# A change to a kernel

A Trainium2 kernel in raw Bass. Each change is traced through the code before it is run; then its result is given, and at the end why.

## The inputs

From the reference program:

~~~python
kernel_name = 'mk_vit_tower_cls_d2_tok_img1024_r4_97586e'
~~~

The reference program's inputs, by name, type and shape:

~~~text
x: float32 [8, 256, 256, 1]
cls_tok: float32 [1, 1, 256]
L0_tok_Wa: float32 [1024, 1]
L0_tok_ba: float32 [1]
L0_tok_Wd1: float32 [3072, 3]
L0_tok_bd1: float32 [3]
L0_tok_Wd2: float32 [12288, 3]
L0_tok_bd2: float32 [3]
L0_tok_Wd3: float32 [49152, 3]
L0_tok_bd3: float32 [3]
L0_attn_Wq: float32 [256, 256]
L0_attn_bq: float32 [256]
L0_attn_Wk: float32 [256, 256]
L0_attn_bk: float32 [256]
L0_attn_Wv: float32 [256, 256]
L0_attn_bv: float32 [256]
L0_attn_Wo: float32 [256, 256]
L0_attn_bo: float32 [256]
L0_ffn_wg: float32 [256, 8]
L0_ffn_W1: float32 [8, 256, 1024]
L0_ffn_b1: float32 [8, 1024]
L0_ffn_W2: float32 [8, 1024, 256]
L0_ffn_b2: float32 [8, 256]
L1_attn_Wq: float32 [256, 512]
L1_attn_Wkv: float32 [256, 1024]
L1_attn_Wo: float32 [512, 256]
L1_attn_bo: float32 [256]
L1_attn_rel_emb: float32 [32, 8]
L1_ffn_w1: float32 [256, 1024]
L1_ffn_b1: float32 [1024]
L1_ffn_w2: float32 [1024, 256]
L1_ffn_b2: float32 [256]
~~~

## The kernel

This version passes the check below. Parts that the changes do not touch are left out, as marked.

~~~python
from contextlib import ExitStack
import numpy as np
import concourse.bass as bass
from concourse import mybir
ALU = mybir.AluOpType
ACT = mybir.ActivationFunctionType
AX = mybir.AxisListType
F32 = mybir.dt.float32
F32R = mybir.dt.float32r
I32 = mybir.dt.int32
U32 = mybir.dt.uint32
P = 128
B = 8
ROWS = 256
D = 256
# ... lines 16 to 18 left out
TPB = ROWS // P
NT = B * TPB
# ... lines 21 to 29 left out
MR = -(-CAP // MT)
SLOTS = E * CAP
FAR = 1 << 20
H1 = 8
HD1 = 64
INNER = H1 * HD1
KI = INNER // P
# ... lines 37 to 40 left out
MATS = {}
def _columns(spec):
    at = 0
# ... lines 44 to 50 left out
def _shape_constants():
    f = np.float32
    m = np.zeros((P, N_MATS), f)
    def put(name, a):
        at, n = MATS[name]
# ... lines 56 to 74 left out
    after = np.zeros((P, B, B))
# ... lines 76 to 81 left out
    before = np.zeros((B, NT, E))
# ... lines 83 to 112 left out
def vit_tower_kernel(nc, dram, out):
    ctx = ExitStack()
    with ctx:
        def sem(name):
            return ctx.enter_context(nc.semaphore(name))
        def sb(name, shape, dt=F32, scope=ctx):
            return scope.enter_context(nc.sbuf_tensor(name, shape, dt))
# ... lines 120 to 123 left out
        bank = [ctx.enter_context(nc.psum_tensor(f"bank{i}", [P, 512], F32)) for i in range(3)]
        kvbank = ctx.enter_context(nc.psum_tensor("kvbank", [P, 2, 512], F32))
        bank += [ctx.enter_context(nc.psum_tensor(f"bank{i}", [P, 512], F32)) for i in range(3, 6)]
        mats = sb("mats", [P, N_MATS])
        def mat(name, parts=P):
            at, n = MATS[name]
            return mats[0:parts, at:at + n]
        ident, ones = mat("ident"), mat("ones")
        hrow = sb("hrow", [P, NT, D])
        hcls = sb("hcls", [B, D])
# ... lines 134 to 149 left out
        bias_rev = nc.dram_tensor("bias_rev", [H1, 2 * ROWS], F32, kind="Internal").ap()
# ... lines 151 to 166 left out
        def high(engine, x, to):
            return (engine.copy if engine is nc.scalar else engine.tensor_copy)(to, x)
        def low_part(engine, x, of, to):
            return engine.tensor_tensor(to, x, of.bitcast(F32), ALU.subtract)
# ... lines 171 to 414 left out
                    ins = nc.tensor.transpose(bank[3][:, B * k:B * k + B], xc0[:, P * k:P * k + P], mat("ident", B)[:, 0:B])
# ... lines 416 to 448 left out
        scope = ExitStack()
# ... lines 450 to 486 left out
        with nc.Block() as block:
            @block.sync
            def _(sp):
# ... lines 490 to 497 left out
                for t in range(TPB):
                    n, at = 1 + P * (t + 1), (1 + P) * t
                    rows = bass.AP(tensor=bias_rev.tensor, offset=ROWS - P * t - P, ap=[[1, P], [2 * ROWS, H1], [1, n]])
# ... lines 501 to 555 left out
            def _(dve):
# ... lines 557 to 567 left out
                def norm0(b, slot):
                    for t in range(TPB):
                        at = bass.ds(b * TPB + t, 1)
# ... lines 571 to 577 left out
                def rotate(b, slot, first):
# ... lines 579 to 581 left out
                    for m in range(KD):
                        cols = slice(ROWS * m, ROWS * m + ROWS)
# ... lines 584 to 594 left out
                def residual(b, slot):
# ... lines 596 to 610 left out
                    for t in range(TPB):
                        at = bass.ds(b * TPB + t, 1)
# ... lines 613 to 619 left out
                def image(b, slot, first, last):
# ... lines 621 to 627 left out
                    nc.vector.tensor_tensor(vtkm[:, :, :], bank[3][:, 0:D].rearrange("p (g n) -> p g n", g=KD),
                                            mat("blocks").rearrange("p (g n) -> p g n", g=KD), ALU.mult).then_inc(s["vtk_ready"], 1)
# ... lines 630 to 636 left out
            def _(act):
                def evac_xt(b, slot, early):
# ... lines 639 to 641 left out
                    nc.scalar.copy(xt0[slot][:, :, :], bank[0][:, :].rearrange("p (k n) -> p k n", k=KD)).then_inc(s["xt_ready"], 1)
                def evac_expert_rows(b):
                    act.wait_ge(s["x1t_ps"], b + 2)
                    nc.scalar.copy(x1t[:, :, :], bank[0][:, :].rearrange("p (k n) -> p k n", k=KD)).then_inc(s["x1t_ready"], 1)
                    act.wait_ge(s["lg_ps"], b + 1)
                    nc.scalar.copy(logits[:, tiles(b), :], bank[0][:, 0:TPB * E].rearrange("p (t e) -> p t e", t=TPB)).then_inc(s["lg_done"], 1)
                evac_xt(0, 0, True)
                act.wait_ge(s["nh"], 2)
                def image(b, slot, first, last):
# ... lines 651 to 655 left out
                    nc.scalar.copy(gs[:, :, :], bank[4][:, :].rearrange("p (g n) -> p g n", g=KD)).then_inc(s["g_ready"], 1)
# ... lines 657 to 659 left out
                    nc.scalar.copy(clsrow[0:1, bass.ds(b, 1), :].rearrange("p o d -> p (o d)"), bank[3][0:1, D:2 * D]).then_inc(s["cls_copied"], 1)
# ... lines 661 to 663 left out
            def _(pe):
# ... lines 665 to 671 left out
                nc.tensor.matmul(bank[1][0:H1, :], emb[:, :], hot[:, :], start=True, stop=True).then_inc(bias["brev_ps"], 1)
# ... lines 673 to 767 left out
        with nc.Block() as block:
# ... lines 769 to 788 left out
            def _(dve):
                dve.wait_ge(s["cls_in"], 16 * B)
                dve.wait_ge(s["hcb"], 1)
                nc.vector.tensor_tensor(hcls[:, :], clsatt[:, :], hcb[:, :], ALU.add).then_inc(s["hcls"], 1)
                dve.wait_ge(s["hcls"], 1)
                nc.vector.bn_stats(statc[:, :], hcls[:, :]).then_inc(s["stat"], 1)
# ... lines 795 to 799 left out
                nc.vector.tensor_scalar(xcls[:, :], hcls[:, :], mvc[:, 0:1], rstdc[:, 0:1], ALU.subtract, ALU.mult).then_inc(s["xcls"], 1)
# ... lines 801 to 808 left out
                nc.vector.tensor_tensor(wt2[:, :, :], oh[:, :, :], mat("order").rearrange("p (t e) -> p t e", e=E), ALU.mult).then_inc(s["oh_w"], 1)
# ... lines 810 to 814 left out
                nc.vector.tensor_tensor(ohcm[:, :, :], rep(oh[0:B, NT, :], 1, NT), mat("before", B).rearrange("p (t e) -> p t e", e=E), ALU.mult).then_inc(s["cls_m"], 1)
# ... lines 816 to 824 left out
                nc.vector.tensor_tensor(wt2[:, :, :], rk[:, :, :], oh[:, :, :], ALU.mult).then_inc(s["step"], 1)
# ... lines 826 to 828 left out
                nc.vector.tensor_tensor(rk[:, :, :], rk[:, :, :], oh[:, :, :], ALU.mult).then_inc(s["step"], 1)
# ... lines 830 to 833 left out
                nc.vector.tensor_scalar(mx, valid, -float(FAR), float(FAR), ALU.mult, ALU.add).then_inc(s["step"], 1)
# ... lines 835 to 840 left out
                nc.vector.tensor_tensor(back_pairs[:, :, 1, :], by_tile(prob), by_tile(valid), ALU.mult).then_inc(s["idx"], 1)
                nc.vector.tensor_scalar(back_cls[:, 0:1].bitcast(U32), slot[0:B, NT:NTC], float(SLOTS - 1), 0.0, ALU.min, ALU.max).then_inc(s["idx"], 1)
                nc.vector.tensor_tensor(back_cls[:, 1:2], prob[0:B, NT:NTC], valid[0:B, NT:NTC], ALU.mult).then_inc(s["idx"], 1)
                dve.wait_ge(w1_high, 1)
                low_part(nc.vector, w1[:, :, :], w1h[0][:, :, :], w1l[0][:, :, :]).then_inc(w1_low, 1)
                dve.wait_ge(w2_high, 1)
                low_part(nc.vector, w2[:, :, :], w2h[0][:, :, :], w2l[0][:, :, :]).then_inc(w2_low, 1)
            @block.scalar
            def _(act):
                for h in range(H1):
                    act.wait_ge(bias["flip_ps"], h + 1)
                    nc.scalar.copy(toeplitz[:, h, :], bank[4 + h % 2][:, 0:SCOLS]).then_inc(bias["flip_out"], 1)
                act.wait_ge(s["xct_ps"], 1)
                nc.scalar.copy(x1ct[:, :, :], bank[0][:, 0:KD * B].rearrange("p (k b) -> p k b", k=KD)).then_inc(s["xct"], 1)
                act.wait_ge(s["lg_ps"], 1)
                nc.scalar.copy(logits[0:B, NT, :], bank[1][0:B, 0:E]).then_inc(s["lg"], 1)
# ... lines 857 to 859 left out
                high(nc.scalar, w1[:, :, :], w1h[0][:, :, :]).then_inc(w1_high, 1)
                act.wait_ge(w2_in, 16)
                high(nc.scalar, w2[:, :, :], w2h[0][:, :, :]).then_inc(w2_high, 1)
# ... lines 863 to 871 left out
                    ins = nc.tensor.transpose(bank[0][:, B * k:B * k + B], xcls[:, P * k:P * k + P], mat("ident", B)[:, 0:B])
# ... lines 873 to 896 left out
        hpairs, hrow = hrow, xrow
        yrow = hpairs
        in_order = sem("in_order")
        scope = ExitStack()
# ... lines 901 to 932 left out
        with nc.Block() as block:
            @block.sync
            def _(sp):
# ... lines 936 to 940 left out
                def rows_in_order():
                    with nc.allow_non_contiguous_dma(reason="a row is a kilobyte"):
                        for t in range(TPB):
                            for r in range(2):
                                some = slice(P // 2 * t, P // 2 * t + P // 2)
                                sp.dma_start(hrow[r:P:2, t:NT:TPB, :], hpairs[some, r:NT:TPB, :]).then_inc(in_order, 16)
# ... lines 947 to 972 left out
            def _(pool):
                def expert(e, slot, use, first, last):
                    if not last:
                        for w, wh, wl, w_high, w_low in ((w1, w1h, w1l, w1_high, w1_low), (w2, w2h, w2l, w2_high, w2_low)):
                            pool.wait_ge(w_high, e + 2)
                            low_part(nc.gpsimd, w[:, :, :], wh[1 - slot][:, :, :], wl[1 - slot][:, :, :]).then_inc(w_low, 1)
                    else:
                        w, parts = attn1_weights[0]
                        pool.wait_ge(l1_high, 1)
                        low_part(nc.gpsimd, w, parts[0], parts[1]).then_inc(l1_low, 1)
                per_expert(pool, expert)
            @block.vector
            def _(dve):
# ... lines 986 to 996 left out
                def expert(e, slot, use, first, last):
                    for m in range(KF + 1):
                        if m < KF:
                            dve.wait_ge(s["gelu"], e * KF + m + 1)
                            high(nc.vector, hraw[:, m % RING, :], hth[:, m, :]).then_inc(s["hth"], 1)
                        if m:
                            dve.wait_ge(s["hth"], e * KF + m)
                            low_part(nc.vector, hraw[:, (m - 1) % RING, :], hth[:, m - 1, :], htl[:, m - 1, :]).then_inc(s["htl"], 1)
                    if not last:
                        rows_low(e + 1)
                    else:
                        for i in (1, 2):
                            w, parts = attn1_weights[i]
                            dve.wait_ge(l1_high, i + 1)
                            low_part(nc.vector, w, parts[0], parts[1]).then_inc(l1_low, 1)
# ... lines 1012 to 1019 left out
            def _(act):
# ... lines 1021 to 1027 left out
                def expert(e, slot, use, first, last):
                    for m in range(KF):
# ... lines 1030 to 1032 left out
                        nc.scalar.activation(hraw[:, m % RING, :], kvbank[:, m % 2, 0:MT * MR], ACT.Gelu, bias=b1t[:, bass.ds(e * KF + m, 1)]).then_inc(s["gelu"], 1)
                    if not last:
                        rows_high(e + 1)
                        for w, wh, w_in, w_high in ((w1, w1h, w1_in, w1_high), (w2, w2h, w2_in, w2_high)):
                            act.wait_ge(w_in, 16 * e + 32)
                            high(nc.scalar, w[:, :, :], wh[1 - slot][:, :, :]).then_inc(w_high, 1)
                    else:
                        act.wait_ge(l1_in, 16 * 4)
                        act.wait_ge(s["y_ps"], E - 1)
                        for w, parts in attn1_weights:
                            high(nc.scalar, w, parts[0]).then_inc(l1_high, 1)
                per_expert(act, expert)
            @block.tensor
            def _(pe):
# ... lines 1047 to 1050 left out
                            ins = nc.tensor.transpose(bank[k][:, MR * t:MR * t + MR], xe[slot][:, t, P * k:P * k + P], mat("ident", MR)[:, 0:MR])
                    ins.then_inc(s["xet_ps"], 1)
                pe.wait_ge(s["b_in"], 32)
                nc.tensor.transpose(bank[5][:, 0:E * KF], b1rows[:, :], mat("ident", E * KF)[:, 0:E * KF]).then_inc(s["b1_ps"], 1)
                turn_rows(0, 0, 1)
                def expert(e, slot, use, first, last):
                    pe.wait_ge(w1_low, e + 1)
                    pe.wait_ge(s["xel"], e + 1)
                    for m in range(KF):
                        if not (first and m < 2):
                            pe.wait_ge(s["gelu"], e * KF + m - 1)
                        for k in range(KD):
                            cols = slice(P * m, P * m + P)
# ... lines 1064 to 1071 left out
                    for t in range(MT):
                        o = bank[3][0:MR, D * t:D * t + D] if t < 2 else bank[4][0:MR, 0:D]
                        rows = slice(MR * t, MR * t + MR)
# ... lines 1075 to 1105 left out
        def statistics3(dve, p):
            for t in range(TP):
                nc.vector.bn_stats(stat3[:, t, :], hrow[:, TP * p + t, :]).then_inc(f["stat"], 1)
# ... lines 1109 to 1134 left out
        def rows_high3(act, p):
            act.wait_ge(f["x_ps"], p + 1)
            for k in range(KD):
                ins = high(nc.scalar, turned3(p, k), x3h[p % 2][:, k, :])
            ins.then_inc(f["xh"], 1)
        def rows_low3(dve, p):
            dve.wait_ge(f["xh"], p + 1)
            for k in range(KD):
                ins = low_part(nc.vector, turned3(p, k), x3h[p % 2][:, k, :], x3l[p % 2][:, k, :])
            ins.then_inc(f["xl"], 1)
        gath = [sem(f"gathered{t}") for t in range(NTC)]
        scope = ExitStack()
# ... lines 1147 to 1152 left out
        varc2 = sb("varc2", [B, 1], scope=scope)
        rstdc2 = sb("rstdc2", [B, 1], scope=scope)
        xc2 = sb("xc2", [B, D], scope=scope)
# ... lines 1156 to 1168 stand in the diff
        vrow = [sb(f"vrow_{i}", [P, TPB, INNER], scope=scope) for i in range(2)]
        sx = [sb(f"sx_{i}", [P, SCOLS], scope=scope) for i in range(2)]
        low = sb("low", [P, 2, TPB], scope=scope)
# ... lines 1172 to 1178 stand in the diff
        names = ("xn2 x2t_ps x2h x2l x2c pick qk_ps even_out odd_out s_ps smax p_done inv norm pt_ps pt_even pt_odd pv "
                 "oth ot wo_ps hb h_done").split()
        s = {n: sem("b_" + n) for n in names}
# ... lines 1182 to 1188 left out
        BIAS_ROWS = (0, 32)
        turned_at = (1, 2 + P, 2 + 2 * P)
        def both(parts, *at):
            return [p[at] for p in parts]
        def unit_out(slot, u):
            kind, m = UNIT[u]
            if kind == "v":
                return vrow[slot][:, m, :], kvbank[:, u % 2, :]
            return qk[slot][:, m if kind == "q" else KI + m, :], kvbank[:, u % 2, 0:POS]
        def attended(c):
            return bank[5][:, ROWS * (c % 2):ROWS * (c % 2) + ROWS]
        with nc.Block() as block:
# ... lines 1201 to 1207 left out
            def _(pool):
                def fetch(t):
                    b, half = divmod(t, TPB)
                    at = back[:, half, 0, b:b + 1].bitcast(U32)
                    nc.gpsimd.indirect_dma_start(yrow[:, t, :], None, ybuf[:, :], bass.IndirectOffsetOnAxis(at, 0)).then_inc(gath[t], 16)
                def picked(slot, column):
                    nc.gpsimd.tensor_copy(pick[slot][:, :], column.broadcast_to([P, P])).then_inc(s["pick"], 1)
                nc.gpsimd.indirect_dma_start(xcls[:, :], None, ybuf[:, :], bass.IndirectOffsetOnAxis(back_cls[:, 0:1].bitcast(U32), 0)).then_inc(gath[NT], 16)
                for t in range(2 * TPB):
# ... lines 1217 to 1225 stand in the diff
                pool.wait_ge(g["var"], 1)
                nc.gpsimd.tensor_tensor(rstdc2[:, :], varc2[:, :], nh2[0:B, 0:1], ALU.pow).then_inc(g["rstd"], 1)
                def deviations(n, t0, t1):
                    pool.wait_ge(g["aggr"], t1)
# ... lines 1230 to 1236 stand in the diff
                    fetch(t)
                nc.gpsimd.tensor_tensor(hcb2[:, :], hcls[:, :], bo1[0:B, :], ALU.add).then_inc(g["hcb"], 1)
# ... lines 1239 to 1242 left out
                def cls_column(b, slot):
                    nc.gpsimd.tensor_copy(x2h[slot][:, :, 0:1], x2cth[:, :, bass.ds(b, 1)])
                    nc.gpsimd.tensor_copy(x2l[slot][:, :, 0:1], x2ctl[:, :, bass.ds(b, 1)]).then_inc(s["x2c"], 1)
                    picked(slot, minus[:, bass.ds(b, 1)])
                def image(b, slot, first, last):
# ... lines 1248 to 1251 left out
                    pool.wait_ge(s["xn2"], b + 1)
                    nc.gpsimd.tensor_tensor(hrow[:, tiles(b), :], hrow[:, tiles(b), :], rep(bo1[:, :], 1, TPB), ALU.add).then_inc(s["hb"], 1)
# ... lines 1254 to 1258 left out
                    if last:
# ... lines 1260 to 1270 left out
                        low_part(nc.gpsimd, w1[:, :, :], up_w[0], up_w[1]).then_inc(f["w_low"], 1)
                        deviations3(pool, 1)
                per_image(pool, image)
            @block.vector
            def _(dve):
# ... lines 1276 to 1282 stand in the diff
                    dve.wait_ge(s["x2h"], b + 1)
                    low_part(nc.vector, bank[0][:, :].rearrange("p (k n) -> p k n", k=KD), x2h[slot][:, :, 1:POS], x2l[slot][:, :, 1:POS]).then_inc(s["x2l"], 1)
# ... lines 1285 to 1288 left out
                def scores(b, c, first):
                    for i in range(2):
                        h = 2 * c + i
                        used = [] if first and c == 0 else [(s["p_done"], H1 * b + h - 1)]
                        waits_apart(dve, (s["s_ps"], H1 * b + h + 1), *used)
                        for t in range(TPB):
                            at, n = tile_at[t], 1 + P * (t + 1)
                            ins = nc.vector.tensor_tensor_reduce(sx[i][:, at:at + n], bank[1 + i][:, at:at + n], toeplitz[:, h, at:at + n],
                                                                 -0.125, 3e38, ALU.add, ALU.min, low[:, i, t:t + 1])
                        ins.then_inc(s["smax"], 1)
                def normalise(b, slot, c):
                    pair = slice(2 * c, 2 * c + 2)
                    dve.wait_ge(s["p_done"], H1 * b + 2 * c + 2)
                    nc.vector.reciprocal(inv[slot][:, :, pair], total[slot][:, :, pair]).then_inc(s["inv"], 1)
                    dve.wait_ge(s["inv"], KI * b + c + 1)
                    for h in (2 * c, 2 * c + 1):
                        for t in range(TPB):
                            keys = prob[:, h, tile_at[t] + 1:tile_at[t] + 1 + P * (t + 1)]
                            ins = nc.vector.tensor_scalar(keys, keys, inv[slot][:, t, h:h + 1], None, ALU.mult)
                        ins.then_inc(s["norm"], 1)
# ... lines 1309 to 1317 stand in the diff
                                                   ALU.add, ALU.subtract).then_inc(s["ot"], 1)
                def residual(b):
                    dve.wait_ge(s["wo_ps"], b + 1)
                    dve.wait_ge(s["hb"], b + 1)
                    nc.vector.tensor_tensor(hrow[:, tiles(b), :], bank[0][:, :].rearrange("p (t d) -> p t d", t=TPB),
                                            hrow[:, tiles(b), :], ALU.add).then_inc(s["h_done"], 1)
                def take(t):
                    dve.wait_ge(gath[t], 16)
                    nc.vector.scalar_tensor_tensor(hrow[:, t, :], yrow[:, t, :], back[:, t % TPB, 1, t // TPB:t // TPB + 1], hrow[:, t, :], ALU.mult, ALU.add).then_inc(g["h2"], 1)
                    dve.wait_ge(g["h2"], t + 1)
# ... lines 1328 to 1333 stand in the diff
                nc.vector.bn_stats(stat2[0:B, NT, :], hcls[:, :]).then_inc(g["statc"], 1)
                dve.wait_ge(g["statc"], 1)
# ... lines 1336 to 1340 left out
                nc.vector.tensor_scalar(xc2[:, :], hcls[:, :], mvc2[:, 0:1], rstdc2[:, 0:1], ALU.subtract, ALU.mult).then_inc(g["xc"], 1)
# ... lines 1342 to 1346 left out
                low_part(nc.vector, turned, x2cth[:, :, :], x2ctl[:, :, :]).then_inc(g["xctl"], 1)
                for at in (POS, 0):
                    ins = low_part(nc.vector, turned[:, :, 0:1], x2h[0][:, :, at:at + 1], x2l[0][:, :, at:at + 1])
                ins.then_inc(g["xctl"], 1)
                rows_low(0, 0)
# ... lines 1352 to 1359 stand in the diff
                normalise(0, 0, 0)
                even_unit(0, 0, 4)
# ... lines 1362 to 1364 left out
                nc.vector.tensor_tensor(hcls[:, :], bank[5][0:B, 0:D], hcb2[:, :], ALU.add).then_inc(g["hcls"], 1)
# ... lines 1366 to 1368 left out
                def beside_last(c):
                    if c == 0:
                        statistics3(dve, 0)
                        nc.vector.bn_stats(statc3[:, :], hcls[:, :]).then_inc(f["statc"], 1)
                        dve.wait_ge(f["statc"], 1)
                        nc.vector.bn_aggr(mvc3[:, :], statc3[:, :]).then_inc(f["aggrc"], 1)
                    elif c == 1:
# ... lines 1376 to 1378 left out
                        nc.vector.tensor_scalar(xc3[:, :], hcls[:, :], mvc3[:, 0:1], rstdc3[:, 0:1], ALU.subtract, ALU.mult).then_inc(f["xc"], 1)
                    elif c == 2:
                        statistics3(dve, 1)
                        rows_low3(dve, 0)
                    else:
                        normalise3(dve, 1)
                        dve.wait_ge(f["b_high"], 1)
                        lows = slice(BIAS_ROWS[1], BIAS_ROWS[1] + 1)
                        low_part(nc.vector, bias_in[lows, :], biases[lows, :], biases[lows, :]).then_inc(f["bias"], 1)
                        dve.wait_ge(f["xch"], 1)
                        low_part(nc.vector, kvbank[:, 0, 0:KD * B].rearrange("p (k b) -> p k b", k=KD), x3ch[:, :, :], x3cl[:, :, :]).then_inc(f["xcl"], 1)
                def image(b, slot, first, last):
                    for c in range(KI):
                        if c + 1 < KI:
# ... lines 1393 to 1405 stand in the diff
                        if c == 2 and not last:
                            even_unit(b + 1, 1 - slot, 0)
                        turned_even(b, c, first)
                        if c + 1 < KI:
# ... lines 1410 to 1415 stand in the diff
                                even_unit(b, slot, 8)
                        elif c == 1 and not last:
                            even_unit(b, slot, 8)
                            rows_low(b + 1, 1 - slot)
                        elif c == 2 and not last:
                            even_unit(b + 1, 1 - slot, 2)
                        elif c == 3 and not last:
# ... lines 1423 to 1432 left out
                out_low(B - 1, (B - 1) % 2, KI - 1)
                residual(B - 1)
            @block.scalar
            def _(act):
                def rows_t(b, slot):
                    act.wait_ge(s["x2t_ps"], b + 1)
                    nc.scalar.copy(x2h[slot][:, :, 1:POS], bank[0][:, :].rearrange("p (k n) -> p k n", k=KD)).then_inc(s["x2h"], 1)
                def odd_unit(b, slot, u):
                    act.wait_ge(s["qk_ps"], UNITS * b + u + 1)
                    to, of = unit_out(slot, u)
                    nc.scalar.copy(to, of).then_inc(s["odd_out"], 1)
                def exponents(b, slot, c, first):
                    for i in range(2):
                        h = 2 * c + i
                        act.wait_ge(s["smax"], H1 * b + h + 1)
                        if not first:
                            act.wait_ge(s["pt_ps"], H1 * b + h + 1 - H1)
                        for t in range(TPB):
                            at, n = tile_at[t], 1 + P * (t + 1)
                            ins = nc.scalar.activation(prob[:, h, at:at + n], sx[i][:, at:at + n], ACT.Exp, bias=low[:, i, t:t + 1],
                                                       scale=-1.0, accum_out=total[slot][:, t, h:h + 1])
                        ins.then_inc(s["p_done"], 1)
# ... lines 1455 to 1463 stand in the diff
                act.wait_ge(g["xct_ps"], 1)
                turned = bank[1][:, 0:KD * B].rearrange("p (k b) -> p k b", k=KD)
                high(nc.scalar, turned, x2cth[:, :, :]).then_inc(g["xct"], 1)
                for at in (POS, 0):
                    ins = high(nc.scalar, turned[:, :, 0:1], x2h[0][:, :, at:at + 1])
                ins.then_inc(g["xct"], 1)
                rows_t(0, 0)
                odd_unit(0, 0, 1)
# ... lines 1472 to 1478 stand in the diff
                exponents(0, 0, 0, True)
# ... lines 1480 to 1489 stand in the diff
                            exponents(b + 1, 1 - slot, 0, False)
                        if c == 0:
                            odd_unit(b, slot, 5)
# ... lines 1493 to 1498 stand in the diff
                                odd_unit(b, slot, 9)
                        elif c == 1 and not last:
                            odd_unit(b, slot, 9)
                            rows_t(b + 1, 1 - slot)
                        if last and c in (1, 2):
                            act.wait_ge(w1_in, 16 * (E + 1))
                            high(nc.scalar, w1[:, c - 1, :], up_w[0][:, c - 1, :]).then_inc(f["w_high"], 1)
                        if last and c == 2:
                            rows_high3(act, 0)
                        if last and c == 3:
                            act.wait_ge(f["xc_ps"], 1)
                            high(nc.scalar, kvbank[:, 0, 0:KD * B].rearrange("p (k b) -> p k b", k=KD), x3ch[:, :, :]).then_inc(f["xch"], 1)
                per_image(act, image)
                out_high(B - 1, (B - 1) % 2, KI - 1)
            @block.tensor
            def _(pe):
                def turn_rows(b, slot):
# ... lines 1516 to 1522 stand in the diff
                    if not (first and u < 2):
                        pe.wait_ge(s["odd_out" if u % 2 else "even_out"], HALF * b + u // 2)
                    x = (x2h[slot], x2l[slot])
                    if kind == "v":
                        pe.wait_ge(s["pick"], b + 1)
                        at = 1 + P * m
# ... lines 1529 to 1536 stand in the diff
                            ins = product(kvbank[:, u % 2, 0:EVEN], w, both(x, slice(0, P), k, slice(0, EVEN)), k == 0, k == KD - 1)
                    ins.then_inc(s["qk_ps"], 1)
                def scores(b, slot, c, first):
                    pe.wait_ge(s["even_out"], HALF * b + QK_OUT[c])
                    pe.wait_ge(s["odd_out"], HALF * b + QK_OUT[c])
                    if not (first and c == 0):
                        pe.wait_ge(s["smax"], H1 * b + 2 * c)
                    for t in range(TPB):
                        at, n = tile_at[t], 1 + P * (t + 1)
                        for i in range(2):
                            rows = slice(HD1 * i, HD1 * i + HD1)
                            ins = nc.tensor.matmul(bank[1 + i][:, at:at + n], qk[slot][rows, c, 1 + P * t:1 + P * t + P],
                                                   qk[slot][rows, KI + c, 0:n], start=True, stop=True)
                            if t == TPB - 1:
                                ins.then_inc(s["s_ps"], 1)
                def turn_probs(b, c, first):
                    for i, copied in enumerate(("pt_even", "pt_odd")):
                        h = 2 * c + i
                        pe.wait_ge(s["norm"], H1 * b + h + 1)
                        if not (first and c == 0):
                            pe.wait_ge(s[copied], KI * b + c)
                        for j, at in enumerate(turned_at):
                            ins = nc.tensor.transpose(bank[3 + i][:, P * j:P * j + P], prob[:, h, at:at + P], ident)
                        ins.then_inc(s["pt_ps"], 1)
                def weighted(b, slot, c, first):
# ... lines 1562 to 1579 stand in the diff
                        for c in range(KI):
                            cols = slice(INNER // 2 * (c % 2), INNER // 2 * (c % 2) + D)
                            ins = product(bank[0][:, D * t:D * t + D], both((oth[slot], otl[slot]), slice(0, P), c, slice(P * t, P * t + P)),
                                          both(wo, slice(0, P), c // 2, cols), c == 0, c == KI - 1)
                    ins.then_inc(s["wo_ps"], 1)
                pe.wait_ge(g["xc"], 1)
                for k in range(KD):
                    ins = nc.tensor.transpose(bank[1][:, B * k:B * k + B], xc2[:, P * k:P * k + P], mat("ident", B)[:, 0:B])
# ... lines 1588 to 1595 left out
                for k in range(KD):
                    ins = product(bank[3][0:B, :], both((x2cth, x2ctl), slice(0, P), k, slice(0, B)),
                                  both(wkv, slice(0, P), k, slice(INNER, 2 * INNER)), k == 0, k == KD - 1)
# ... lines 1599 to 1602 left out
                pe.wait_ge(g["oc"], 1)
                for k in range(KI):
                    ins = nc.tensor.transpose(bank[4][:, B * k:B * k + B], oc[:, P * k:P * k + P], mat("ident", B)[:, 0:B])
                ins.then_inc(g["oct_ps"], 1)
                pe.wait_ge(g["ocl"], 1)
                unit(0, 0, 4, True)
                pe.wait_ge(g["oct"], 1)
                for k in range(KI):
                    ins = nc.tensor.matmul(bank[5][0:B, 0:D], oct_[:, k, :], wo1[:, k, :], start=(k == 0), stop=(k == KI - 1))
                ins.then_inc(g["oo_ps"], 1)
                def image(b, slot, first, last):
                    for c in range(KI):
                        if c + 1 < KI:
                            scores(b, slot, c + 1, False)
                        elif not last:
# ... lines 1618 to 1620 left out
                        elif c == 1 and not first:
                            project(b - 1, 1 - slot)
                        elif c == 2 and not last:
# ... lines 1624 to 1626 left out
                            unit(b + 1, 1 - slot, 1, False)
                        elif c == 3 and not last:
                            unit(b + 1, 1 - slot, 3, False)
# ... lines 1630 to 1635 stand in the diff
                            if last:
                                unit(b, slot, 8, False)
                                unit(b, slot, 9, False)
                        elif c == 1 and not last:
# ... lines 1640 to 1642 left out
                                pe.wait_ge(s["h_done"], b)
                            turn_rows(b + 1, 1 - slot)
                        elif c == 2 and not last:
# ... lines 1646 to 1654 stand in the diff
                            for k in range(KD):
# ... lines 1656 to 1661 stand in the diff
        scope = ExitStack()
        x3h.append(sb("x3h_1", [P, KD, W], F32R, scope=scope))
        x3l.append(sb("x3l_1", [P, KD, W], F32R, scope=scope))
# ... lines 1665 to 1699 left out
        with nc.Block() as block:
            @block.sync
            def _(sp):
                for p in range(NP):
                    for i in range(2):
                        sp.wait_ge(s["h_out"], rows_out(2 * p + i))
                        b = 2 * p + i
                        sp.dma_start(out[b, 1:POS, :].rearrange("(t p) d -> p t d", p=P), hrow[:, TPB * b:TPB * b + TPB, :]).then_inc(out_stored, 16)
                    if p == 1:
                        sp.wait_ge(s["h_out"], 5)
                        sp.dma_start(out[:, 0, :], hcls[:, :]).then_inc(out_stored, 16)
# ... lines 1711 to 1716 left out
            def _(dve):
# ... lines 1718 to 1726 left out
                def right(k):
                    dve.wait_ge(s["part"], k.done())
                    dve.wait_ge(s["gl"], k.done(2))
                    nc.vector.scalar_tensor_tensor(k.gr, k.part, -PART_ONE, k.gr, ALU.add, ALU.mult).then_inc(s["right"], 1)
                def left(k):
                    dve.wait_ge(s["part"], k.done())
                    dve.wait_ge(s["gl"], k.done(2))
                    nc.vector.scalar_tensor_tensor(k.gl, k.part, -PART_ONE - 1.0, k.gl, ALU.add, ALU.mult).then_inc(s["left"], 1)
# ... lines 1735 to 1748 left out
                def store(p, i):
                    n = 2 * p + i
                    at = TPB * n
                    dve.wait_ge(s["z"], TPB * n + TPB)
                    nc.vector.scalar_tensor_tensor(hrow[:, at:at + TPB, :], z[i][:, :, :], -ROUND, hrow[:, at:at + TPB, :], ALU.add, ALU.add).then_inc(s["h_out"], 1)
                for c in range(N_ROWS + 3):
# ... lines 1755 to 1778 left out
                    if c < N_ROWS:
# ... lines 1780 to 1788 left out
                        if c == CLS_DOWN + 3:
                            dve.wait_ge(s["zc"], 1)
                            nc.vector.scalar_tensor_tensor(hcls[:, :], zc[:, :], -ROUND, hcls[:, :], ALU.add, ALU.add).then_inc(s["h_out"], 1)
# ... lines 1792 to 1794 left out
            def _(act):
                def round_in(k):
# ... lines 1797 to 1801 left out
                    else:
                        act.wait_ge(s["h_ps"], k.c + 1)
                        nc.scalar.activation(k.hq, kvbank[:, k.c % 2, :], ACT.Identity, bias=shift[:, 2:3]).then_inc(s["hq"], 1)
# ... lines 1805 to 1836 left out
            def _(pe):
                def up(c):
                    p, m = divmod(c, KF)
                    cols = slice(P * m, P * m + P)
# ... lines 1841 to 1849 left out
                def up_cls():
                    for m in range(KF):
                        cols = slice(P * m, P * m + P)
# ... lines 1853 to 1908 left out
~~~

## The check

Each version is built for the chip and then run in the instruction-level simulator with its race detector on. The run must end, and the outputs must be finite and agree with the reference within bounds. A version can fail by a data race, a semaphore race, a deadlock, NaN or inf, wrong values, a read of memory that it has not written, or a refusal by the build. The simulator fills memory that was never written with NaN and refuses most reads of bytes that still belong to an earlier tile.

## Change 1, to the kernel above

~~~diff
--- before.py
+++ after.py
@@ -1156,13 +1156,13 @@
         x2cth = sb("x2cth", [P, KD, B], F32R, scope=scope)
         x2ctl = sb("x2ctl", [P, KD, B], F32R, scope=scope)
         oc = sb("oc", [B, INNER], scope=scope)
-        och = sb("och", [P, INNER], F32R, scope=scope)
-        ocl = sb("ocl", [P, INNER], F32R, scope=scope)
+        ocr = sb("ocr", [P, INNER], F32R, scope=scope)
+        LOW_AT = 32
         oct_ = sb("oct", [P, KI, B], scope=scope)
         minus = sb("minus", [P, B], scope=scope)
         hcb2 = sb("hcb2", [B, D], scope=scope)
         g = {n: sem("g_" + n) for n in "h2 h2c stat statc aggr aggrc var rstd nh minus xc xct_ps xct xctl oc_ps oc oc_zero och ocl oct_ps oct oo_ps hcb hcls".split()}
-        xn2 = [sb(f"xn2_{i}", [P, TPB, D], scope=scope) for i in range(2)]
+        xn2 = sb("xn2", [P, TPB, D], scope=scope)
         x2h = [sb(f"x2h_{i}", [P, KD, EVEN], F32R, scope=scope) for i in range(2)]
         x2l = [sb(f"x2l_{i}", [P, KD, EVEN], F32R, scope=scope) for i in range(2)]
         qk = [sb(f"qk_{i}", [P, 2 * KI, POS], scope=scope) for i in range(2)]
@@ -1172,7 +1172,7 @@
         prob = sb("prob", [P, H1, SCOLS], scope=scope)
         total = [sb(f"total_{i}", [P, TPB, H1], scope=scope) for i in range(2)]
         inv = [sb(f"inv_{i}", [P, TPB, H1], scope=scope) for i in range(2)]
-        pt = [sb(f"pt_{i}", [P, 3 * P], scope=scope) for i in range(2)]
+        pt = [[sb(f"pt_{i}{j}", [P, 3 * P], scope=scope) for j in range(2)] for i in range(2)]
         oth = [sb(f"oth_{i}", [P, KI, ROWS], F32R, scope=scope) for i in range(2)]
         otl = [sb(f"otl_{i}", [P, KI, ROWS], F32R, scope=scope) for i in range(2)]
         pick = [sb(f"pick_{i}", [P, P], F32R, scope=scope) for i in range(2)]
@@ -1217,9 +1217,7 @@
                     fetch(t)
                 nc.gpsimd.memset(nh2[:, :], -0.5).then_inc(g["nh"], 1)
                 nc.gpsimd.memset(bias_in[:, :], 0.0).then_inc(f["b_zero"], 1)
-                nc.gpsimd.tensor_scalar(minus[:, :], ident[:, 0:B], -1.0, None, ALU.mult).then_inc(g["minus"], 1)
-                nc.gpsimd.memset(och[:, :].bitcast(F32), 0.0).then_inc(g["oc_zero"], 1)
-                nc.gpsimd.memset(ocl[:, :].bitcast(F32), 0.0).then_inc(g["oc_zero"], 1)
+                nc.gpsimd.memset(ocr[:, :].bitcast(F32), 0.0).then_inc(g["oc_zero"], 1)
                 pool.wait_ge(g["nh"], 1)
                 pool.wait_ge(g["aggrc"], 1)
                 nc.gpsimd.tensor_scalar(varc2[:, :], mvc2[:, 1:2], EPS, None, ALU.add).then_inc(g["var"], 1)
@@ -1230,7 +1228,7 @@
                     nc.gpsimd.tensor_scalar(var2[:, t0:t1], mv2[:, t0:t1, 1], EPS, None, ALU.add).then_inc(g["var"], 1)
                     pool.wait_ge(g["var"], n)
                     nc.gpsimd.tensor_tensor(rstd2[:, t0:t1], var2[:, t0:t1], nh2[:, t0:t1], ALU.pow).then_inc(g["rstd"], 1)
-                pool.wait_ge(g["minus"], 1)
+                pool.wait_ge(g["minus"], 2)
                 picked(0, minus[:, 0:1])
                 deviations(2, 0, TPB)
                 for t in range(2 * TPB, NT):
@@ -1276,7 +1274,7 @@
                 def norm2(b, slot):
                     for t in range(TPB):
                         at = bass.ds(b * TPB + t, 1)
-                        ins = nc.vector.tensor_scalar(xn2[slot][:, t, :], hrow[:, at, :].rearrange("p o d -> p (o d)"),
+                        ins = nc.vector.tensor_scalar(xn2[:, t, :], hrow[:, at, :].rearrange("p o d -> p (o d)"),
                                                       mv2[:, at, 0:1].rearrange("p o d -> p (o d)"), rstd2[:, at], ALU.subtract, ALU.mult)
                     ins.then_inc(s["xn2"], 1)
                 def rows_low(b, slot):
@@ -1309,9 +1307,9 @@
                 def turned_even(b, c, first):
                     h = 2 * c
                     dve.wait_ge(s["pt_ps"], H1 * b + h + 1)
-                    if not (first and c == 0):
-                        dve.wait_ge(s["pv"], H1 * b + h)
-                    nc.vector.tensor_copy(pt[0][:, :], bank[3][:, 0:3 * P]).then_inc(s["pt_even"], 1)
+                    if not (first and c < 2):
+                        dve.wait_ge(s["pv"], H1 * b + h - 2)
+                    nc.vector.tensor_copy(pt[0][c % 2][:, :], bank[3][:, 0:3 * P]).then_inc(s["pt_even"], 1)
                 def out_low(b, slot, c):
                     dve.wait_ge(s["oth"], KI * b + c + 1)
                     nc.vector.scalar_tensor_tensor(otl[slot][:, c, :], attended(c), oct_[:, c, bass.ds(b, 1)], oth[slot][:, c, :].bitcast(F32),
@@ -1328,6 +1326,10 @@
                     nc.vector.bn_stats(stat2[:, t, :], hrow[:, t, :]).then_inc(g["stat"], 1)
                     dve.wait_ge(g["stat"], t + 1)
                     nc.vector.bn_aggr(mv2[:, t, :], stat2[:, t, :]).then_inc(g["aggr"], 1)
+                nc.vector.tensor_scalar(minus[:, :], ident[:, 0:B], -1.0, None, ALU.mult).then_inc(g["minus"], 1)
+                dve.wait_ge(g["minus"], 1)
+                lows = slice(LOW_AT, LOW_AT + B)
+                nc.vector.tensor_scalar(minus[lows, :], ident[lows, lows], -1.0, None, ALU.mult).then_inc(g["minus"], 1)
                 dve.wait_ge(gath[NT], 16)
                 nc.vector.scalar_tensor_tensor(hcls[:, :], xcls[:, :], back_cls[:, 1:2], hcls[:, :], ALU.mult, ALU.add).then_inc(g["h2c"], 1)
                 dve.wait_ge(g["h2c"], 1)
@@ -1352,8 +1354,7 @@
                 take(TPB)
                 even_unit(0, 0, 0)
                 dve.wait_ge(g["och"], 1)
-                dve.wait_ge(g["oc_zero"], 2)
-                low_part(nc.vector, oc[:, :], och[0:B, :], ocl[0:B, :]).then_inc(g["ocl"], 1)
+                low_part(nc.vector, oc[:, :], ocr[0:B, :], ocr[LOW_AT:LOW_AT + B, :]).then_inc(g["ocl"], 1)
                 even_unit(0, 0, 2)
                 take(TPB + 1)
                 scores(0, 0, True)
@@ -1393,13 +1394,8 @@
                             scores(b, c + 1, False)
                         elif not last:
                             scores(b + 1, 0, False)
-                        if c:
-                            out_low(b, slot, c - 1)
-                        elif not first:
-                            out_low(b - 1, 1 - slot, KI - 1)
                         if c == 0 and not last:
-                            if not first:
-                                dve.wait_ge(s["x2t_ps"], b)
+                            dve.wait_ge(s["x2t_ps"], b + 1)
                             norm2(b + 1, 1 - slot)
                         if c == 1 and not first:
                             residual(b - 1)
@@ -1410,6 +1406,10 @@
                             normalise(b, slot, c + 1)
                         elif not last:
                             normalise(b + 1, 1 - slot, 0)
+                        if c:
+                            out_low(b, slot, c - 1)
+                        elif not first:
+                            out_low(b - 1, 1 - slot, KI - 1)
                         if c == 0:
                             even_unit(b, slot, 6)
                             if last:
@@ -1455,9 +1455,9 @@
                 def turned_odd(b, c, first):
                     h = 2 * c + 1
                     act.wait_ge(s["pt_ps"], H1 * b + h + 1)
-                    if not (first and c == 0):
-                        act.wait_ge(s["pv"], H1 * b + h - 1)
-                    nc.scalar.copy(pt[1][:, :], bank[4][:, 0:3 * P]).then_inc(s["pt_odd"], 1)
+                    if not (first and c < 2):
+                        act.wait_ge(s["pv"], H1 * b + h - 3)
+                    nc.scalar.copy(pt[1][c % 2][:, :], bank[4][:, 0:3 * P]).then_inc(s["pt_odd"], 1)
                 def out_high(b, slot, c):
                     act.wait_ge(s["pv"], H1 * b + 2 * c + 2)
                     nc.scalar.activation(oth[slot][:, c, :], attended(c), ACT.Identity, bias=oct_[:, c, bass.ds(b, 1)]).then_inc(s["oth"], 1)
@@ -1472,7 +1472,7 @@
                 act.wait_ge(g["oc_ps"], 1)
                 nc.scalar.copy(oc[:, :], bank[3][0:B, :]).then_inc(g["oc"], 1)
                 act.wait_ge(g["oc_zero"], 1)
-                high(nc.scalar, bank[3][0:B, :], och[0:B, :]).then_inc(g["och"], 1)
+                high(nc.scalar, bank[3][0:B, :], ocr[0:B, :]).then_inc(g["och"], 1)
                 odd_unit(0, 0, 3)
                 act.wait_ge(g["oct_ps"], 1)
                 nc.scalar.copy(oct_[:, :, :], bank[4][:, 0:KI * B].rearrange("p (k b) -> p k b", k=KI)).then_inc(g["oct"], 1)
@@ -1480,10 +1480,6 @@
                 act.wait_ge(g["oct"], 1)
                 def image(b, slot, first, last):
                     for c in range(KI):
-                        if c:
-                            out_high(b, slot, c - 1)
-                        elif not first:
-                            out_high(b - 1, 1 - slot, KI - 1)
                         if c + 1 < KI:
                             exponents(b, slot, c + 1, first)
                         elif not last:
@@ -1493,6 +1489,10 @@
                         elif c > 1 and not last:
                             odd_unit(b + 1, 1 - slot, 2 * c - 3)
                         turned_odd(b, c, first)
+                        if c:
+                            out_high(b, slot, c - 1)
+                        elif not first:
+                            out_high(b - 1, 1 - slot, KI - 1)
                         if c == 0:
                             odd_unit(b, slot, 7)
                             if last:
@@ -1516,7 +1516,7 @@
                     pe.wait_ge(s["xn2"], b + 1)
                     for k in range(KD):
                         for t in range(TPB):
-                            ins = nc.tensor.transpose(bank[0][:, ROWS * k + P * t:ROWS * k + P * t + P], xn2[slot][:, t, P * k:P * k + P], ident)
+                            ins = nc.tensor.transpose(bank[0][:, ROWS * k + P * t:ROWS * k + P * t + P], xn2[:, t, P * k:P * k + P], ident)
                     ins.then_inc(s["x2t_ps"], 1)
                 def unit(b, slot, u, first):
                     kind, m = UNIT[u]
@@ -1529,8 +1529,7 @@
                         for k in range(KD):
                             product(kvbank[:, u % 2, :], both(x, slice(0, P), k, slice(at, at + P)),
                                     both(wkv, slice(0, P), k, slice(INNER, 2 * INNER)), k == 0, False)
-                        nc.tensor.matmul(kvbank[:, u % 2, :], pick[slot][:, :], ocl[:, :], start=False, stop=False)
-                        ins = nc.tensor.matmul(kvbank[:, u % 2, :], pick[slot][:, :], och[:, :], start=False, stop=True)
+                        ins = nc.tensor.matmul(kvbank[:, u % 2, :], pick[slot][:, :], ocr[:, :], start=False, stop=True)
                     else:
                         for k in range(KD):
                             w = both(wq if kind == "q" else wkv, slice(0, P), k, slice(P * m, P * m + P))
@@ -1562,18 +1561,18 @@
                     if c == 0:
                         pe.wait_ge(s["even_out"], HALF * b + V_OUT)
                         pe.wait_ge(s["odd_out"], HALF * b + V_OUT)
-                    if not (first and c < 2):
-                        pe.wait_ge(s["ot"], KI * b + c - 1)
+                    if not (first and c == 0):
+                        pe.wait_ge(s["ot"], KI * b + c)
                     pe.wait_ge(s["pt_even"], KI * b + c + 1)
                     pe.wait_ge(s["pt_odd"], KI * b + c + 1)
                     for i in range(2):
                         rows = slice(HD1 * i, HD1 * i + HD1)
                         cols = slice(P * c + HD1 * i, P * c + HD1 * i + HD1)
-                        nc.tensor.matmul(attended(c)[rows, :], vrow[slot][:, 0, cols], pt[i][:, 0:ROWS], start=True, stop=False)
+                        nc.tensor.matmul(attended(c)[rows, :], vrow[slot][:, 0, cols], pt[i][c % 2][:, 0:ROWS], start=True, stop=False)
                     for i in range(2):
                         rows = slice(HD1 * i, HD1 * i + HD1)
                         cols = slice(P * c + HD1 * i, P * c + HD1 * i + HD1)
-                        nc.tensor.matmul(attended(c)[rows, P:ROWS], vrow[slot][:, 1, cols], pt[i][:, ROWS:ROWS + P], start=False, stop=True).then_inc(s["pv"], 1)
+                        nc.tensor.matmul(attended(c)[rows, P:ROWS], vrow[slot][:, 1, cols], pt[i][c % 2][:, ROWS:ROWS + P], start=False, stop=True).then_inc(s["pv"], 1)
                 def project(b, slot):
                     pe.wait_ge(s["ot"], KI * b + KI)
                     for t in range(TPB):
@@ -1630,6 +1629,12 @@
                         if last and c == 2:
                             turn_rows3(pe, 0)
                         turn_probs(b, c, first)
+                        if first and c == 1:
+                            pe.wait_ge(g["hcls"], 1)
+                        if c:
+                            weighted(b, slot, c - 1, first)
+                        elif not first:
+                            weighted(b - 1, 1 - slot, KI - 1, False)
                         if c == 0:
                             unit(b, slot, 6, False)
                             unit(b, slot, 7, False)
@@ -1646,9 +1651,6 @@
                             unit(b + 1, 1 - slot, 2, False)
                         elif c == 3 and not last:
                             unit(b + 1, 1 - slot, 4, False)
-                        if first and c == 0:
-                            pe.wait_ge(g["hcls"], 1)
-                        weighted(b, slot, c, first)
                         if last and c == 3:
                             pe.wait_ge(f["xl"], 1)
                             pe.wait_ge(f["xc"], 1)
@@ -1656,6 +1658,7 @@
                                 ins = nc.tensor.transpose(kvbank[:, 0, B * k:B * k + B], xc3[:, P * k:P * k + P], mat("ident", B)[:, 0:B])
                             ins.then_inc(f["xc_ps"], 1)
                 per_image(pe, image)
+                weighted(B - 1, (B - 1) % 2, KI - 1, False)
                 pe.wait_ge(s["h_done"], B - 1)
                 project(B - 1, (B - 1) % 2)
         scope.close()
~~~

### Trace

1. The hunks in order.
 - och and ocl become one [P, INNER] F32R buffer `ocr`, with low rows at partition 32. `xn2` becomes single. `pt` becomes 2×2.
 - Pool: the `minus` write is removed, one memset of `ocr` remains, and the wait on minus becomes 2.
 - `norm2` writes the single `xn2`.
 - `turned_even`: pt[0][c%2], pv threshold H1*b+h-2.
 - DVE writes `minus` in two steps, and low_part targets ocr[32:40].
 - DVE image loop: norm2 waits x2t_ps b+1, and out_low moves after normalise.
 - ACT: turned_odd uses pt[1][c%2] with pv H1*b+h-3, `high` goes to ocr[0:B], and out_high moves after turned_odd.
 - PE: turn_rows reads `xn2`, `unit` has one correction matmul, weighted waits ot KI*b+c and is delayed one c, and the last one follows per_image.

2. Space per partition: och/ocl 4096 to 2048, xn2 4096 to 2048, pt 3072 to 6144. The net is 1024 bytes less.

3. Do both halves of `minus` hold the right values? The first write gives -ident[:, 0:8], so rows 0..7 are right and rows 32..39 are -0. After `dve.wait_ge(g["minus"], 1)` the second writes minus[32:40, :] from ident[32:40, 32:40], an 8×8 block, input and output both from partition 32. Column b is then -1 at rows b and 32+b. `pool.wait_ge(g["minus"], 2)` precedes picked(0). On the DVE queue only definitions precede the two writes among the printed lines, and nothing there waits on that Pool step. Pool's earlier wait on aggrc depends on the DVE statistics, which follow the `minus` writes. No cycle.

4. Is `ocr` fully written before PE reads it? Pool memsets all 128 rows (oc_zero 1). ACT waits oc_zero 1, writes rows 0..7 and increments och. DVE waits och 1 and writes rows 32..39. The removed oc_zero 2 wait is covered through ACT, since there is now only one memset. PE waits g["ocl"] 1 before unit(0,0,4). The low_part inputs oc and ocr[0:8] both start at partition 0; the Trainium skill's Vector page warns about two SBUF inputs in different quadrants, and that does not occur. An output in another quadrant is only a held instruction there. The matmul contracts 128 rows, all written: -(high[b] + low[b]), the same sum the two matmuls gave. The last product before it has stop False, and this one ends the group.

5. Can norm2(b+1) overwrite `xn2` too early? It waits x2t_ps b+1, and turn_rows(b) raises the count to b+1. For b=0 that is the prologue's turn; for b=3 it waits 4, raised in image 2 at c=1. turn_rows(b+1) waits xn2 b+2 and comes in image b at c=1, after norm2 at c=0. Closed both ways.

6. `pt` reuse. After weighted(b,c'), pv = 8b+2c'+2. turned_even(b,c) waits 8b+2c-2, which is weighted c-2. turned_odd: h-3 = 2c-2, the same. Image 0: c=2 waits 2, so weighted(0,0) is done, and it used parity 0. Image 1: c=0 waits 6, weighted(0,2), parity 0; c=1 waits 8, weighted(0,3), parity 1. Image 7, c=3: 60 = 56+2·1+2, weighted(7,1). The reader takes the same parity and waits pt_even and pt_odd KI*b+c+1. Closed.

7. Bank 5. Both attended halves share one bank, so PE must not write one half while ACT or DVE reads the other; the PSUM page counts any same-bank, same-quadrant overlap as a collision. Formerly out_low(c-1) preceded turned_even(c) on DVE, so pt_even covered it. That order is gone. Does a line replace it? `pe.wait_ge(s["ot"], KI*b + c)`: weighted(b,c) runs after out_low(c-1), which itself waited oth from out_high(c-1). For weighted(1,0) it is ot 4, which is out_low(0,3). ACT's out_high(c+1) waits for weighted(c+1), hence for out_low(c), so ACT and DVE do not overlap there either. The earlier bank 5 use, oo_ps read into hcls, is covered by `pe.wait_ge(g["hcls"], 1)` at first, c=1, just before weighted(0,0). Nothing writes bank 5 at c=0 of the first image.

8. Deadlock, image b, trip c=1. PE: scores(2), project(b-1), turn_probs(1), weighted(0), then more. project waits ot 4b, from out_low(b-1,3) in DVE's c=0 trip. That needs out_high(b-1,3) in ACT's c=0 trip, after turned_odd(b,0), which needs PE's turn_probs(b,0) and then weighted(b-1,3), both at c=0. DVE's residual at c=1 waits wo_ps b from that project, ahead of turned_even(1); project needs only c=0 work. weighted(0) needs pt of c=0 and ot 4b. DVE's normalise(2) waits p_done from ACT's exponents(2), first on ACT's trip, which needs smax from DVE's own scores(2). out_low(0) then waits out_high(0), which waits weighted(0). Every edge points back.

9. Last trip, b=7, c=3. PE: turn_probs(3), weighted(2), the xl and xc waits, the xc3 transposes, then weighted(7,3) after per_image. ACT takes xch after xc_ps, then out_high(7,3). DVE finishes beside_last(3) on xch, then out_low(7,3) and residual(7). project(7) waits ot 32. At c=0 of the last image, units 6 to 9 follow weighted(6,3), while the DVE and ACT evacuations follow out_low and out_high of (6,3). No cycle.

10. Lifetimes stretched by the delay. weighted(b-1,3) reads vrow[1-slot] in image b, c=0. The next v writes to that slot are for image b+1: DVE's unit 4 waits qk_ps of a PE unit at c=3, and unit 5 is one image later. If UNIT places v elsewhere the table is left out, but every b+1 unit printed is at c≥2. oth[slot] is rewritten by out_high(b,0), after weighted(b,0), and project(b-2) precedes that in PE order; the TensorE page states that matmuls complete in program order. `oct_` is read by DVE only after oth. Turn banks 3 and 4 keep their copied waits.

11. The riskiest access is PE's write of one bank 5 half beside the drain of the other, and the raised ot threshold closes it. The `xn2` and `pt` thresholds match their buffer counts, and no unordered access or wait cycle appears in the printed lines. The remaining doubt lies in left-out waits on Pool and in the UNIT table. The forecast is a pass.

Verdict before the run: it passes the check (chance of passing: 88 in 100).

### Result

The version passed the check. It also gave the right result on a Trainium2 chip.

## Why change 1 passed

A near version failed with a data race:

~~~text
PsumBankConflict: PSUM bank conflict (core 0): PE WRITE(bank5) and the earlier DVE READ(bank5) both use PSUM bank 7, partitions 0-31, and nothing orders them: the earlier instruction is DVE instruction #687 and engine PE is only synchronized with DVE instructions through #686.
[cut]
~~~

From that version to this one:

~~~diff
--- before.py
+++ after.py
@@ -1562,6 +1562,6 @@
                         pe.wait_ge(s["even_out"], HALF * b + V_OUT)
                         pe.wait_ge(s["odd_out"], HALF * b + V_OUT)
-                    if not (first and c < 2):
-                        pe.wait_ge(s["ot"], KI * b + c - 1)
+                    if not (first and c == 0):
+                        pe.wait_ge(s["ot"], KI * b + c)
                     pe.wait_ge(s["pt_even"], KI * b + c + 1)
                     pe.wait_ge(s["pt_odd"], KI * b + c + 1)
~~~

The weak place is bank 5. `attended(c)` puts alternate heads' pairs in two halves of that one bank, so `weighted(b, c)` on PE may not write while DVE's `out_low(b, c - 1)` still reads the other half. In the kernel before the change, `out_low(c - 1)` stood ahead of `turned_even(c)` on DVE. The wait on `pt_even` for `KI * b + c + 1` therefore covered it, and the looser `ot` threshold `KI * b + c - 1` was enough.

The change moves `out_low` behind `turned_even` and `normalise`, so that cover is gone. The line that replaces it is `pe.wait_ge(s["ot"], KI * b + c)`, the count `out_low(b, c - 1)` raises.

The near version kept the old threshold. Its message names a PE write and the DVE read #687 of `bank5`, with PE synchronized only through #686. That gap of one fits: `turn_probs(c + 1)` waits for `norm`, which `normalise(c + 1)` raises just before `out_low(c - 1)`. Number 687 is thus likely that `scalar_tensor_tensor`.

The deciding rule is in the Trainium skill's PSUM page and in the message: two engines on one bank and quadrant must be ordered, even at disjoint columns. The near version on a chip: not run.

The trace in hindsight. The forecast was right. Step 7 decided it: it saw that both halves share bank 5, that `pt_even` no longer covers `out_low(c - 1)`, and that the raised `ot` threshold does. Step 10 rested on the left-out UNIT table for the lifetime of `vrow`, and step 11 left open the unseen Pool waits; the pass in the simulator and the right result on the chip raise no fault there.

To carry over. When a drain of a shared PSUM bank is moved behind another instruction on its engine, check which semaphore had covered it through the old order, and whether the next writer of that bank now waits for the drain's own count.
